# A change to a kernel

A Trainium2 kernel in raw Bass. Each change is traced through the code before it is run; then its result is given, and at the end why.

## The inputs

From the reference program:

~~~python
kernel_name = 'mk_flamingo_gated_d1_seqx_r4_356e8e'
~~~

The reference program's inputs, by name, type and shape:

~~~text
x: float32 [8, 256, 512]
ctx_2048: float32 [8, 256, 512]
g_xattn: float32 [1]
g_ffn: float32 [1]
L0_xattn_theta_w: float32 [128, 256]
L0_xattn_theta_b: float32 [128]
L0_xattn_phi_w: float32 [128, 256]
L0_xattn_phi_b: float32 [128]
L0_xattn_g_w: float32 [128, 256]
L0_xattn_g_b: float32 [128]
L0_xattn_ln_gamma: float32 [128, 512]
L0_xattn_ln_beta: float32 [128, 512]
L0_xattn_out_w: float32 [256, 128]
L0_xattn_out_b: float32 [256]
L0_ffn_Wg: float32 [8, 512, 512]
L0_ffn_Wu: float32 [8, 512, 512]
L0_ffn_Wd: float32 [8, 512, 512]
L0_ffn_Wr: float32 [512, 8]
L0_ffn_temperature: float32 [1]
~~~

## The kernel

This version passes the check below. Parts that the changes do not touch are left out, as marked.

~~~python
import math
from contextlib import ExitStack
import concourse.bass as bass
from concourse import mybir
F32 = mybir.dt.float32
F16 = mybir.dt.float16
U32 = mybir.dt.uint32
ALU = mybir.AluOpType
ACT = mybir.ActivationFunctionType
AX = mybir.AxisListType
ABSMAX = bass.bass_isa.ReduceOp.absmax
P = 128
LN_EPS = 1e-5
GOLDEN_CENTER = 1.0 / math.e
GOLDEN_LOWER = 0.5 - math.log(4.0 / 3.0)
ZONE_LOW = math.log(GOLDEN_LOWER / (1.0 - GOLDEN_LOWER))
EXPONENT_BITS = 0x7F800000
XSCALE = 1024.0
TOP = 2.0 ** 14
TINY = 2.0 ** -100
def build(nc, x, ctx_in, g_xattn, g_ffn, theta_w, theta_b, phi_w, phi_b, g_w, g_b, ln_gamma, ln_beta,
          out_w, out_b, Wg, Wu, Wd, Wr, temperature, out):
    NB, C, T = x.shape
    L = theta_w.shape[0]
    E, D, F = Wg.shape
    CT = C // P
    TT = T // P
    KD = D // P
    KF = F // P
    NT = NB * CT
    TB = 512
    TPB = TB // P
    NBLK = NB * C // TB
    STEPS = E * NBLK
    PAIR = 2 * NBLK
# ... lines 36 to 40 left out
    with ExitStack() as stack:
        def sb(name, shape, dt=F32):
            return stack.enter_context(nc.sbuf_tensor(name, shape, dt))
        def sem(name):
            return stack.enter_context(nc.semaphore(name))
        bank = [stack.enter_context(nc.psum_tensor(f"bank{i}", [P, 512], F32)) for i in range(8)]
# ... lines 47 to 53 left out
        gates = sb("gates", [P, 2])
        inv_temp = sb("inv_temp", [P, 1])
        logits = sb("logits", [P, NT, E])
        mix = sb("mix", [P, NT, E])
        wh1 = sb("wh1", [P, 3, KD, F], F16)
        wl1 = sb("wl1", [P, 3, KD, F], F16)
        def borrowed(of, w, tiles):
            return of[:, w:w + tiles // 2].rearrange("p w k n -> p (w k n)").bitcast(F32) \
                .rearrange("p (j t) -> p j t", t=T)
# ... lines 63 to 105 left out
        total = sb("total", [P, 6, NT])
        rank = sb("rank", [P, NT, E])
        wraw = sb("wraw", [P, 3, KD, F])
        wh = [sb("wh0", [P, 3, KD, F], F16), wh1]
        wl = [sb("wl0", [P, 3, KD, F], F16), wl1]
        silu = sb("silu", [P, 2, TB])
        hbuf = sb("hbuf", [P, KF, TB])
        hh = [sb(f"hh{i}", [P, KF, TB], F16) for i in range(2)]
        hl = [sb(f"hl{i}", [P, KF, TB], F16) for i in range(2)]
        ROUTER, WEIGHTS, HIDDEN = 0, 1, 3
        am = sb("am", [P, 5, 3])
        am_all = sb("am_all", [P, 5, 3])
        pow2 = sb("pow2", [P, 5, 3])
        scale = sb("scale", [P, 5, 3])
        unscale = sb("unscale", [P, 5, 3])
        ham = sb("ham", [P, KF])
# ... lines 122 to 131 left out
        ps_gate = [bank[0], bank[2]]
        ps_up = [bank[1], bank[3]]
        ps_down = [bank[4], bank[5], bank[6], bank[7]]
        const_ready = sem("const_ready")
# ... lines 136 to 142 left out
        projT_ready = sem("projT_ready")
# ... lines 144 to 155 left out
        theta_mm = sem("theta_mm")
# ... lines 157 to 183 left out
        acc_added = sem("acc_added")
# ... lines 185 to 194 left out
        logits_ready = sem("logits_ready")
# ... lines 196 to 200 left out
        route_z = sem("route_z")
        route_exp = sem("route_exp")
        route_step = sem("route_step")
        route_dist = sem("route_dist")
        route_w = sem("route_w")
        mix_ready = sem("mix_ready")
        w_loaded = sem("w_loaded")
        w_am = sem("w_am")
        w_am_all = sem("w_am_all")
        w_scaled = sem("w_scaled")
        wh_ready = sem("wh_ready")
        wl_ready = sem("wl_ready")
        gate_mm = sem("gate_mm")
        up_mm = sem("up_mm")
        silu_ready = sem("silu_ready")
        h_done = sem("h_done")
        ham_done = sem("ham_done")
        h_am = sem("h_am")
        h_am_all = sem("h_am_all")
        h_scaled = sem("h_scaled")
        hh_ready = sem("hh_ready")
        hl_ready = sem("hl_ready")
# ... lines 223 to 226 left out
        PROJ_LOADS, BIAS_LOADS, SMALL_LOADS = 4, 3, 8
        def at(i, turn):
            return isinstance(i, int) and i == turn
        def wait_apart(eng, signal, value):
            if not isinstance(value, int):
                value = eng.snap(value)
            eng.wait_ge(const_ready, 1)
            eng.wait_ge(signal, value)
        block = stack.enter_context(nc.Block())
        LOOP_FROM, LOOP_TO, LAST_TURN = 4, NB - 1, NB + 2
        def turns(eng, turn, after=lambda i: None):
            for i in range(-1, LOOP_FROM):
                turn(i, lambda k, i=i: 0 <= i - k < NB)
            with eng.Fori(LOOP_FROM, LOOP_TO) as i:
                turn(i, lambda k: True)
            for i in range(LOOP_TO, LAST_TURN + 1):
                turn(i, lambda k, i=i: 0 <= i - k < NB)
                after(i)
        def steps(eng, first, turn):
            first()
            with eng.Fori(0, E // 2 - 1) as m:
                for u in range(PAIR):
                    turn(m * PAIR + u, m * 2 + u // NBLK, u, True)
            m = E // 2 - 1
            for u in range(PAIR):
                turn(m * PAIR + u, m * 2 + u // NBLK, u, u < PAIR - 1)
        @block.sync
        def _(sp):
            def load_x(b):
                if not isinstance(b, int) or b >= 1:
                    wait_apart(sp, x_loaded, b * 16)
                sp.dma_start(acc[:, bass.ds(b * CT, CT), :], x_v[b]).then_inc(x_loaded, 16)
            def load_in2(b):
                if not isinstance(b, int) or b >= 1:
                    wait_apart(sp, theta_mm, b)
                    wait_apart(sp, res_ready, b * CT)
                sp.dma_start(in2[:, :, :], ctx_v[b]).then_inc(in2_loaded, 16)
            load_x(0)
            load_in2(0)
            sp.dma_start(proj_raw[:, 0:2, :], theta_w.rearrange("l (k p) -> l k p", p=P)).then_inc(proj_loaded, 16)
            sp.dma_start(proj_raw[:, 2:4, :], phi_w.rearrange("l (k p) -> l k p", p=P)).then_inc(proj_loaded, 16)
            sp.dma_start(proj_raw[:, 4:6, :], g_w.rearrange("l (k p) -> l k p", p=P)).then_inc(proj_loaded, 16)
            sp.dma_start(proj_raw[:, 6:8, :], out_w.rearrange("(k p) l -> p k l", p=P)).then_inc(proj_loaded, 16)
            load_x(1)
            sp.wait_ge(theta_mm, 1)
            for i in range(3):
                sp.dma_start(wraw[:, i], w_v[i][0]).then_inc(w_loaded, 16)
            with sp.Fori(1, NB - 1) as b:
                load_in2(b)
                load_x(b + 1)
            load_in2(NB - 1)
            with sp.Fori(1, E) as e:
                sp.wait_ge(wh_ready, e * 3)
                wait_apart(sp, wl_ready, e * 3)
                for i in range(3):
                    sp.dma_start(wraw[:, i], w_v[i][e]).then_inc(w_loaded, 16)
            for blk in range(NBLK):
                for t in range(TPB):
                    sp.wait_ge(combined, (STEPS - NBLK + blk) * TPB + t + 1)
                    n = blk * TPB + t
                    sp.dma_start(out_v[:, n, :], acc[:, n, :]).then_inc(stored, 16)
            sp.wait_ge(stored, 16 * NT)
        @block.gpsimd
        def _(pool):
            nc.gpsimd.memset(ident[:], 0.0).then_inc(ident_zero, 1)
            nc.gpsimd.memset(mean_w[:], 1.0 / P).then_inc(const_ready, 1)
            nc.gpsimd.memset(neg_half[:], -0.5).then_inc(const_ready, 1)
            pool.wait_ge(ident_zero, 1)
            nc.gpsimd.affine_select(out=ident[:], in_=ident[:], compare_op=ALU.not_equal, fill=1.0, base=0,
                                    pattern=[[-1, P]], channel_multiplier=1).then_inc(const_ready, 1)
            for e in range(E):
                nc.gpsimd.memset(rank[:, :, e], float(E - e)).then_inc(const_ready, 1)
            pool.wait_ge(const_ready, 3)
            def turn(i, has):
                if has(2):
                    pool.wait_ge(veh_ready, i - 2 + 1)
                    nc.gpsimd.tensor_tensor(rstdh[:], veh[:], neg_half[:, 0:1], ALU.pow).then_inc(rstdh_ready, 1)
                if has(0):
                    if at(i, 0):
                        pool.wait_ge(gates_ready, 1)
                        pool.wait_ge(small_loaded, 16 * SMALL_LOADS)
                    if has(1):
                        wait_apart(pool, res_added, i * CT)
                    wait_apart(pool, in2_loaded, i * 16 + 16)
                    for j in range(CT):
                        nc.gpsimd.tensor_scalar(res[:, j], in2[:, j], out_bc[:, j:j + 1], gates[:, 0:1],
                                                ALU.add, ALU.mult).then_inc(res_ready, 1)
                    pool.wait_ge(in1_ready, i * CT + CT)
                    for j in range(CT):
                        pool.wait_ge(res_ready, i * CT + j + 1)
                        a = acc[:, bass.ds(i * CT + j, 1), :].rearrange("p a t -> p (a t)")
                        nc.gpsimd.tensor_tensor(a, a, res[:, j], ALU.add).then_inc(res_added, 1)
                if has(-1):
                    pool.wait_ge(ve1_ready, i + 2)
                    nc.gpsimd.tensor_tensor(rstd1[:], ve1[:], neg_half[:], ALU.pow).then_inc(rstd1_ready, 1)
                if has(2):
                    pool.wait_ge(ve2_ready, i - 2 + 1)
                    nc.gpsimd.tensor_tensor(rstd2[:], ve2[:], neg_half[:], ALU.pow).then_inc(rstd2_ready, 1)
                if at(i, 0):
                    pool.wait_ge(wr_am, 1)
                    nc.gpsimd.partition_all_reduce(am_all[:, ROUTER, 0:1], am[:, ROUTER, 0:1], P, ABSMAX) \
                        .then_inc(wr_am_all, 1)
                if at(i, 1):
                    all_reduce_weights(0, 0)
            def all_reduce_weights(e, par):
                wait_apart(pool, w_am, e * 3 + 3)
                nc.gpsimd.partition_all_reduce(am_all[:, WEIGHTS + par, :], am[:, WEIGHTS + par, :], P, ABSMAX) \
                    .then_inc(w_am_all, 1)
            def all_reduce_hidden(s, hp):
                wait_apart(pool, h_am, s + 1)
                nc.gpsimd.partition_all_reduce(am_all[:, HIDDEN + hp, 0:1], am[:, HIDDEN, 0:1], P, ABSMAX) \
                    .then_inc(h_am_all, 1)
            def step_turn(s, e, u, more):
                if more:
                    all_reduce_hidden(s + 1, (u + 1) % 2)
                if u % NBLK == 0 and not at(e, E - 1):
                    all_reduce_weights(e + 1, (u // NBLK + 1) % 2)
            turns(pool, turn)
            steps(pool, lambda: all_reduce_hidden(0, 0), step_turn)
        def proj_w(which, k):
            return projT[:, 2 * which + k, :]
        @block.scalar
        def _(act):
# ... lines 350 to 364 left out
            def turn(i, has):
# ... lines 366 to 411 left out
                if has(3):
# ... lines 413 to 422 left out
                if at(i, 2):
                    for w in range(3):
                        weights_high(0, 0, w)
            def weights_high(e, par, w):
                act.wait_ge(w_scaled, e + 1)
                nc.scalar.activation(wh[par][:, w], wraw[:, w], ACT.Copy, scale=scale[:, WEIGHTS + par, w:w + 1]) \
                    .then_inc(wh_ready, 1)
            act.wait_ge(bias_loaded, 16 * BIAS_LOADS)
            turns(act, turn)
            act.wait_ge(route_z, 1)
            nc.scalar.activation(plane[:, 1], plane[:, 0], ACT.Exp, scale=-1.0).then_inc(route_exp, 1)
            act.wait_ge(route_dist, 1)
            nc.scalar.activation(plane[:, 4], plane[:, 3], ACT.Exp, scale=-1.0 / 0.1).then_inc(route_exp, 1)
            nc.scalar.activation(plane[:, 5], plane[:, 3], ACT.Exp, scale=-1.0 / 0.3).then_inc(route_exp, 1)
            def silu_of(s, par):
                for f in range(KF):
                    act.wait_ge(gate_mm, s * KF + f + 1)
                    if not isinstance(s, int) or s * KF + f >= 2:
                        act.wait_ge(h_done, s * KF + f - 1)
                    nc.scalar.activation(silu[:, f % 2], ps_gate[f % 2][:], ACT.Silu, scale=unscale[:, WEIGHTS + par, 0:1]) \
                        .then_inc(silu_ready, 1)
            def hidden_high(s, hp):
                act.wait_ge(h_scaled, s + 1)
                nc.scalar.activation(hh[hp][:], hbuf[:], ACT.Copy, scale=scale[:, HIDDEN + hp, 0:1]) \
                    .then_inc(hh_ready, 1)
            def step_turn(s, e, u, more):
                last = at(e, E - 1)
                if more:
                    silu_of(s + 1, (u + 1) // NBLK % 2)
                    hidden_high(s + 1, (u + 1) % 2)
                if u % NBLK == 1 and not last:
                    act.wait_ge(gate_mm, s * KF + KF)
                    for w in range(3):
                        weights_high(e + 1, (u // NBLK + 1) % 2, w)
            steps(act, lambda: (silu_of(0, 0), hidden_high(0, 0)), step_turn)
        @block.vector
        def _(dve):
            def power_scale(slot, n, scaling, turn, extra):
                sl, seen = slice(0, n), turn * 4
                nc.vector.tensor_scalar(am_all[:, slot, sl], am_all[:, slot, sl], TINY, None, ALU.max) \
                    .then_inc(scaling, 1)
                dve.wait_ge(scaling, seen + 1)
                nc.vector.tensor_scalar(pow2[:, slot, sl].bitcast(U32), am_all[:, slot, sl].bitcast(U32),
                                        EXPONENT_BITS, None, ALU.bitwise_and).then_inc(scaling, 1)
                dve.wait_ge(scaling, seen + 2)
                nc.vector.reciprocal(scale[:, slot, sl], pow2[:, slot, sl]).then_inc(scaling, 1)
                nc.vector.tensor_scalar(unscale[:, slot, sl], pow2[:, slot, sl], extra / TOP, None, ALU.mult) \
                    .then_inc(scaling, 1)
                dve.wait_ge(scaling, seen + 4)
                return nc.vector.tensor_scalar(scale[:, slot, sl], scale[:, slot, sl], TOP, None, ALU.mult)
            def router_weights():
                nc.vector.reciprocal(inv_temp[:], gate_raw[:, 2:3]).then_inc(temp_ready, 1)
                nc.vector.tensor_reduce(am[:, 0, 0:1], wr_raw[:].rearrange("p k e -> p (k e)"), AX.X, ALU.max,
                                        apply_absolute_value=True).then_inc(wr_am, 1)
                dve.wait_ge(wr_am_all, 1)
                power_scale(ROUTER, 1, wr_scaling, 0, 1.0 / XSCALE).then_inc(wr_scaled, 1)
                dve.wait_ge(wr_scaled, 1)
                dve.wait_ge(wrh_ready, 1)
                nc.vector.scalar_tensor_tensor(wrl, wr_raw[:], scale[:, ROUTER, 0:1], wrh, ALU.mult,
                                               ALU.subtract).then_inc(wrl_ready, 1)
            def weights_max(e, par):
                dve.wait_ge(w_loaded, e * 48 + 48)
                for w in range(3):
                    nc.vector.tensor_reduce(am[:, WEIGHTS + par, w:w + 1], wraw[:, w].rearrange("p k n -> p (k n)"),
                                            AX.X, ALU.max, apply_absolute_value=True).then_inc(w_am, 1)
            def weights_scale(e, par):
                dve.wait_ge(w_am_all, e + 1)
                power_scale(WEIGHTS + par, 3, w_scaling, e, 1.0 / XSCALE).then_inc(w_scaled, 1)
            def weights_low(e, par, which=(0, 1, 2)):
                dve.wait_ge(w_scaled, e + 1)
                for w in which:
                    dve.wait_ge(wh_ready, e * 3 + w + 1)
                    nc.vector.scalar_tensor_tensor(
                        wl[par][:, w].rearrange("p k n -> p (k n)"), wraw[:, w].rearrange("p k n -> p (k n)"),
                        scale[:, WEIGHTS + par, w:w + 1], wh[par][:, w].rearrange("p k n -> p (k n)"),
                        ALU.mult, ALU.subtract).then_inc(wl_ready, 1)
            def turn(i, has):
                if has(2):
                    dve.wait_ge(var_mm, i - 1)
                    nc.vector.tensor_scalar(veh[:], ps_var, LN_EPS, None, ALU.add).then_inc(veh_ready, 1)
                    if has(3):
                        dve.wait_ge(hid_ready, i - 2)
# ... lines 505 to 517 left out
                if has(0):
                    for j in range(TT):
                        dve.wait_ge(score_mm, i * TT + j + 1)
                        nc.vector.tensor_reduce(nmax[:, j:j + 1], ps_score[j][:], AX.X, ALU.max,
                                                negate=True).then_inc(rowmax_ready, 1)
                if has(-1):
                    wait_apart(dve, x_loaded, i * 16 + 32)
# ... lines 525 to 544 left out
                if has(-1):
# ... lines 546 to 548 left out
                    for j in range(CT):
                        a = acc[:, bass.ds((i + 1) * CT + j, 1), :].rearrange("p a t -> p (a t)")
                        nc.vector.tensor_scalar(in1[:, j], a, mv1[:, j, 0:1], rstd1[:, j:j + 1], ALU.subtract,
                                                ALU.mult).then_inc(in1_ready, 1)
                if has(1):
                    dve.wait_ge(mu_mm, i)
                    nc.vector.tensor_copy(muh[:], ps_mu).then_inc(mu_read, 1)
                    dve.wait_ge(mu_read, i * 2 - 1)
                    nc.vector.tensor_tensor(dh[:], mvh[:, 0:1], muh[:], ALU.subtract).then_inc(mu_read, 1)
                    dve.wait_ge(mu_read, i * 2)
                    nc.vector.scalar_tensor_tensor(vh[:], dh[:], dh[:], mvh[:, 1:2], ALU.mult, ALU.add) \
# ... lines 560 to 596 left out
                if at(i, 1):
                    weights_max(0, 0)
                if at(i, 2):
                    weights_scale(0, 0)
                if at(i, 3):
                    weights_low(0, 0, (0, 1))
                if at(i, NB):
                    weights_low(0, 0, (2,))
            turns(dve, turn)
            count = [0]
            def link(ins):
                count[0] += 1
                ins.then_inc(route_step, 1)
                dve.wait_ge(route_step, count[0])
            def per_token(n):
                return total[:, n, :].unsqueeze(2).broadcast_to([P, NT, E])
            Z, EXPZ, INH, DIST, W, FB, T1, T2, M1, M2 = range(10)
            pl = [plane[:, n] for n in range(10)]
            dve.wait_ge(logits_ready, NB)
            dve.wait_ge(const_ready, 3 + E)
            nc.vector.tensor_scalar(pl[Z], logits[:], unscale[:, ROUTER, 0:1], inv_temp[:], ALU.mult, ALU.mult) \
                .then_inc(route_z, 1)
            dve.wait_ge(route_exp, 1)
            link(nc.vector.tensor_scalar(pl[EXPZ], pl[EXPZ], 1.0, None, ALU.add))
            link(nc.vector.reciprocal(pl[INH], pl[EXPZ]))
            link(nc.vector.tensor_scalar(pl[T2], pl[INH], GOLDEN_CENTER, None, ALU.subtract))
            nc.vector.scalar_tensor_tensor(pl[DIST], pl[T2], -1.0, pl[T2], ALU.mult, ALU.max) \
                .then_inc(route_dist, 1)
            dve.wait_ge(route_z, 1)
            link(nc.vector.tensor_scalar(pl[T1], pl[Z], ZONE_LOW, None, ALU.is_ge))
            link(nc.vector.scalar_tensor_tensor(pl[T1], pl[Z], 0.0, pl[T1], ALU.is_le, ALU.mult))
            dve.wait_ge(route_exp, 3)
            link(nc.vector.tensor_tensor(pl[W], pl[W], pl[T1], ALU.mult))
            link(nc.vector.reduce_sum(total[:, 0, :], pl[W], AX.X))
            link(nc.vector.tensor_scalar(total[:, 0, :], total[:, 0, :], 1e-8, None, ALU.is_lt))
            link(nc.vector.tensor_copy(pl[T1], pl[FB]))
            for m in (M1, M2):
# ... lines 634 to 639 left out
            link(nc.vector.tensor_tensor(pl[M1], pl[M1], pl[M2], ALU.add))
            link(nc.vector.tensor_tensor(pl[FB], pl[FB], pl[M1], ALU.mult))
            link(nc.vector.reduce_sum(total[:, 1, :], pl[FB], AX.X))
            link(nc.vector.tensor_scalar(total[:, 1, :], total[:, 1, :], 1e-8, None, ALU.max))
            link(nc.vector.reciprocal(total[:, 2, :], total[:, 1, :]))
            link(nc.vector.tensor_tensor(pl[FB], pl[FB], per_token(2), ALU.mult))
            link(nc.vector.tensor_tensor(pl[FB], pl[FB], per_token(0), ALU.mult))
            link(nc.vector.tensor_scalar(total[:, 3, :], total[:, 0, :], -1.0, 1.0, ALU.mult, ALU.add))
            link(nc.vector.tensor_tensor(pl[W], pl[W], per_token(3), ALU.mult))
            link(nc.vector.tensor_tensor(pl[W], pl[W], pl[FB], ALU.add))
            link(nc.vector.reduce_sum(total[:, 1, :], pl[W], AX.X))
            link(nc.vector.tensor_scalar(total[:, 1, :], total[:, 1, :], 1e-8, None, ALU.max))
            link(nc.vector.reciprocal(total[:, 2, :], total[:, 1, :]))
            link(nc.vector.tensor_scalar(total[:, 2, :], total[:, 2, :], gates[:, 1:2], None, ALU.mult))
            nc.vector.tensor_tensor(mix[:], pl[W], per_token(2), ALU.mult).then_inc(mix_ready, 1)
            dve.wait_ge(mix_ready, 1)
            def hidden(s, par):
                for f in range(KF):
                    if f == 0 and (not isinstance(s, int) or s >= 1):
                        dve.wait_ge(hh_ready, s)
                        dve.wait_ge(hl_ready, s)
                    dve.wait_ge(up_mm, s * KF + f + 1)
                    dve.wait_ge(silu_ready, s * KF + f + 1)
                    nc.vector.scalar_tensor_tensor(hbuf[:, f], ps_up[f % 2][:], unscale[:, WEIGHTS + par, 1:2],
                                                   silu[:, f % 2], ALU.mult, ALU.mult).then_inc(h_done, 1)
                    dve.wait_ge(h_done, s * KF + f + 1)
                    nc.vector.tensor_reduce(ham[:, f:f + 1], hbuf[:, f], AX.X, ALU.max,
                                            apply_absolute_value=True).then_inc(ham_done, 1)
                dve.wait_ge(ham_done, s * KF + KF)
                nc.vector.tensor_reduce(am[:, HIDDEN, 0:1], ham[:], AX.X, ALU.max).then_inc(h_am, 1)
            def hidden_split(s, hp):
                dve.wait_ge(h_am_all, s + 1)
                power_scale(HIDDEN + hp, 1, h_scaling, s, XSCALE).then_inc(h_scaled, 1)
                dve.wait_ge(h_scaled, s + 1)
                dve.wait_ge(hh_ready, s + 1)
                nc.vector.scalar_tensor_tensor(
                    hl[hp][:].rearrange("p k n -> p (k n)"), hbuf[:].rearrange("p k n -> p (k n)"),
                    scale[:, HIDDEN + hp, 0:1], hh[hp][:].rearrange("p k n -> p (k n)"), ALU.mult, ALU.subtract) \
                    .then_inc(hl_ready, 1)
            def combine(s, e, u):
                hp, par, blk = u % 2, u // NBLK % 2, u % NBLK
                ei = slice(e, e + 1) if isinstance(e, int) else bass.ds(e, 1)
                nc.vector.tensor_scalar(coef[:, hp], mix[:, blk * TPB:(blk + 1) * TPB, ei].rearrange("p a e -> p (a e)"),
                                        unscale[:, HIDDEN + hp, 0:1], unscale[:, WEIGHTS + par, 2:3], ALU.mult, ALU.mult) \
                    .then_inc(coef_ready, 1)
                dve.wait_ge(coef_ready, s + 1)
                for t in range(TPB):
                    dve.wait_ge(down_mm, s * TPB + t + 1)
                    a = acc[:, blk * TPB + t, :]
                    nc.vector.scalar_tensor_tensor(a, ps_down[t][:], coef[:, hp, t:t + 1], a, ALU.mult, ALU.add) \
                        .then_inc(combined, 1)
            def first():
                hidden(0, 0)
                hidden_split(0, 0)
            def step_turn(s, e, u, more):
                last = at(e, E - 1)
                local, other = u % NBLK, (u // NBLK + 1) % 2
                if more:
                    hidden(s + 1, (u + 1) // NBLK % 2)
                if local == 1 and not last:
                    weights_scale(e + 1, other)
                if more:
                    hidden_split(s + 1, (u + 1) % 2)
                combine(s, e, u)
                if local == 0 and not last:
                    weights_max(e + 1, other)
                if local == 1 and not last:
                    weights_low(e + 1, other)
            steps(dve, first, step_turn)
        @block.tensor
        def _(pe):
            pe.wait_ge(const_ready, 3)
            pe.wait_ge(proj_loaded, 16 * PROJ_LOADS)
            for n in range(2):
# ... lines 714 to 716 left out
            pe.wait_ge(projT_ready, 2)
            def turn(i, has):
# ... lines 719 to 762 left out
                if has(0):
# ... lines 764 to 785 left out
                if has(2):
                    pe.wait_ge(hid_ready, i - 1)
                    for j in range(CT):
# ... lines 789 to 792 left out
                        if has(3):
                            pe.wait_ge(acc_added, (i - 3) * CT + j + 1)
                        nc.tensor.matmul(ps_out[j][:], out_wT(j), hid[:], start=True, stop=True).then_inc(out_mm, 1)
                if has(3):
# ... lines 797 to 813 left out
            def out_wT(j):
                return projT[:, 6 + j, :]
            def gate_up(s, e, blk, par, tiles=range(KF)):
                tok = slice(blk * TB, (blk + 1) * TB)
                if blk == 0:
                    pe.wait_ge(wh_ready, e * 3 + 3)
                    pe.wait_ge(wl_ready, e * 3 + 3)
                for f in tiles:
                    cols = slice(f * P, (f + 1) * P)
                    for w, ps, done, used in ((0, ps_gate, gate_mm, silu_ready), (1, ps_up, up_mm, h_done)):
                        if not isinstance(s, int) or s * KF + f >= 2:
                            pe.wait_ge(used, s * KF + f - 1)
                        for k in range(KD):
                            a, b = wh[par][:, w, k, cols], wl[par][:, w, k, cols]
                            nc.tensor.matmul(ps[f % 2][:], a, xh[:, k, tok], start=(k == 0), stop=False)
                            nc.tensor.matmul(ps[f % 2][:], a, xl[:, k, tok], start=False, stop=False)
                            last = nc.tensor.matmul(ps[f % 2][:], b, xh[:, k, tok], start=False, stop=(k == KD - 1))
                        last.then_inc(done, 1)
            def down(s, hp, par):
                if at(s, STEPS - 1):
                    pe.wait_ge(combined, s * TPB)
                pe.wait_ge(hh_ready, s + 1)
                pe.wait_ge(hl_ready, s + 1)
                for t in range(TPB):
                    rows = slice(t * P, (t + 1) * P)
                    for k in range(KF):
                        a, b = hh[hp][:, k, rows], hl[hp][:, k, rows]
                        nc.tensor.matmul(ps_down[t][:], a, wh[par][:, 2, k, :], start=(k == 0), stop=False)
                        nc.tensor.matmul(ps_down[t][:], a, wl[par][:, 2, k, :], start=False, stop=False)
                        last = nc.tensor.matmul(ps_down[t][:], b, wh[par][:, 2, k, :], start=False,
                                                stop=(k == KF - 1))
                    last.then_inc(down_mm, 1)
            def step_turn(s, e, u, more):
                if more:
                    n = u + 1
                    gate_up(s + 1, e + (1 if n % NBLK == 0 else 0), n % NBLK, n // NBLK % 2)
                down(s, u % 2, u // NBLK % 2)
            def after(i):
                if at(i, NB):
                    pe.wait_ge(exp_done, NB * TT)
                    gate_up(0, 0, 0, 0, range(0, 1))
                if at(i, NB + 1):
                    pe.wait_ge(acc_added, NB * CT)
                    gate_up(0, 0, 0, 0, range(1, 2))
            turns(pe, turn, after)
            steps(pe, lambda: gate_up(0, 0, 0, 0, range(2, KF)), step_turn)
_INS = ['x', 'ctx_2048', 'g_xattn', 'g_ffn', 'L0_xattn_theta_w', 'L0_xattn_theta_b', 'L0_xattn_phi_w',
# ... lines 861 to 863 left out
def kernel(**inputs):
# ... lines 865 to 869 left out
    for name in _INS:
        a = _np.ascontiguousarray(inputs[name])
        arrays[f"in_{name}_dram"] = a
        args.append(nc.dram_tensor(f"in_{name}_dram", a.shape, mybir.dt.from_np(a.dtype), kind="ExternalInput").ap())
    args.append(nc.dram_tensor("out_0_dram", inputs['x'].shape, F32, kind="ExternalOutput").ap())
# ... lines 875 to 878 left out
~~~

## The check

Each version is built for the chip and then run in the instruction-level simulator with its race detector on. The run must end, and the outputs must be finite and agree with the reference within bounds. A version can fail by a data race, a semaphore race, a deadlock, NaN or inf, wrong values, a read of memory that it has not written, or a refusal by the build. The simulator fills memory that was never written with NaN and refuses most reads of bytes that still belong to an earlier tile. The race detector takes semaphore waits and drains, with what follows from them, as order. Queue order serves between TensorE's matmuls and transposes, except in the row-tile case below; on another engine it does not order a compute instruction's write after an earlier compute instruction's read, whatever the distance. It also counts as data races, when nothing orders them, two engines on one PSUM bank and 32-partition quadrant, reads included; two matmuls from different row tiles of one tiling mode into one bank and quadrant; and two Pool instructions in which different Q7 cores both read or both write the same 16 partitions, the cores being counted from each operand's start partition. A wait on an engine's compute instruction covers its earlier compute instructions. Most reads of SBUF or PSUM bytes last written under another tensor's name are refused, padding included.

## Change 1, to the kernel above

~~~diff
--- before.py
+++ after.py
@@ -202,7 +202,6 @@
         route_exp = sem("route_exp")
         route_step = sem("route_step")
         route_dist = sem("route_dist")
-        route_w = sem("route_w")
         mix_ready = sem("mix_ready")
         w_loaded = sem("w_loaded")
         w_am = sem("w_am")
@@ -242,13 +241,13 @@
             for i in range(LOOP_TO, LAST_TURN + 1):
                 turn(i, lambda k, i=i: 0 <= i - k < NB)
                 after(i)
-        def steps(eng, first, turn):
+        def steps(eng, first, turn, done=0):
             first()
             with eng.Fori(0, E // 2 - 1) as m:
-                for u in range(PAIR):
-                    turn(m * PAIR + u, m * 2 + u // NBLK, u, True)
+                for u in range(done, done + PAIR):
+                    turn(m * PAIR + u, m * 2 + u // NBLK, u % PAIR, True)
             m = E // 2 - 1
-            for u in range(PAIR):
+            for u in range(done, PAIR):
                 turn(m * PAIR + u, m * 2 + u // NBLK, u, u < PAIR - 1)
         @block.sync
         def _(sp):
@@ -268,10 +267,11 @@
             sp.dma_start(proj_raw[:, 4:6, :], g_w.rearrange("l (k p) -> l k p", p=P)).then_inc(proj_loaded, 16)
             sp.dma_start(proj_raw[:, 6:8, :], out_w.rearrange("(k p) l -> p k l", p=P)).then_inc(proj_loaded, 16)
             load_x(1)
-            sp.wait_ge(theta_mm, 1)
+            load_in2(1)
+            load_x(2)
             for i in range(3):
                 sp.dma_start(wraw[:, i], w_v[i][0]).then_inc(w_loaded, 16)
-            with sp.Fori(1, NB - 1) as b:
+            with sp.Fori(2, NB - 1) as b:
                 load_in2(b)
                 load_x(b + 1)
             load_in2(NB - 1)
@@ -316,6 +316,8 @@
                         pool.wait_ge(res_ready, i * CT + j + 1)
                         a = acc[:, bass.ds(i * CT + j, 1), :].rearrange("p a t -> p (a t)")
                         nc.gpsimd.tensor_tensor(a, a, res[:, j], ALU.add).then_inc(res_added, 1)
+                if at(i, LOOP_TO):
+                    first_weights_low(1)
                 if has(-1):
                     pool.wait_ge(ve1_ready, i + 2)
                     nc.gpsimd.tensor_tensor(rstd1[:], ve1[:], neg_half[:], ALU.pow).then_inc(rstd1_ready, 1)
@@ -326,8 +328,19 @@
                     pool.wait_ge(wr_am, 1)
                     nc.gpsimd.partition_all_reduce(am_all[:, ROUTER, 0:1], am[:, ROUTER, 0:1], P, ABSMAX) \
                         .then_inc(wr_am_all, 1)
-                if at(i, 1):
+                if at(i, 2):
                     all_reduce_weights(0, 0)
+                if at(i, 3):
+                    first_weights_low(0)
+                if at(i, NB):
+                    first_weights_low(2)
+            def first_weights_low(w):
+                pool.wait_ge(w_scaled, 1)
+                pool.wait_ge(wh_ready, w + 1)
+                nc.gpsimd.scalar_tensor_tensor(
+                    wl[0][:, w].rearrange("p k n -> p (k n)"), wraw[:, w].rearrange("p k n -> p (k n)"),
+                    scale[:, WEIGHTS, w:w + 1], wh[0][:, w].rearrange("p k n -> p (k n)"),
+                    ALU.mult, ALU.subtract).then_inc(wl_ready, 1)
             def all_reduce_weights(e, par):
                 wait_apart(pool, w_am, e * 3 + 3)
                 nc.gpsimd.partition_all_reduce(am_all[:, WEIGHTS + par, :], am[:, WEIGHTS + par, :], P, ABSMAX) \
@@ -409,6 +422,8 @@
                     if has(1):
                         act.wait_ge(tx_mm, i)
                     nc.scalar.copy(gx[:].rearrange("p a l -> p (a l)"), ps_gx[:]).then_inc(gx_ready, 1)
+                if at(i, 3):
+                    weights_high(0, 0, 0)
                 if has(3):
                     for m in range(2):
                         act.wait_ge(xT_mm, (i - 3) * 2 + m + 1)
@@ -420,27 +435,33 @@
                     act.wait_ge(wr_scaled, 1)
                     nc.scalar.activation(wrh, wr_raw[:], ACT.Copy, scale=scale[:, ROUTER, 0:1]) \
                         .then_inc(wrh_ready, 1)
-                if at(i, 2):
-                    for w in range(3):
-                        weights_high(0, 0, w)
+                if at(i, 3):
+                    weights_high(0, 0, 1)
+                if at(i, LOOP_TO):
+                    weights_high(0, 0, 2)
             def weights_high(e, par, w):
                 act.wait_ge(w_scaled, e + 1)
                 nc.scalar.activation(wh[par][:, w], wraw[:, w], ACT.Copy, scale=scale[:, WEIGHTS + par, w:w + 1]) \
                     .then_inc(wh_ready, 1)
+            def silu_of(s, par, f):
+                act.wait_ge(gate_mm, s * KF + f + 1)
+                if not isinstance(s, int) or s * KF + f >= 2:
+                    act.wait_ge(h_done, s * KF + f - 1)
+                nc.scalar.activation(silu[:, f % 2], ps_gate[f % 2][:], ACT.Silu, scale=unscale[:, WEIGHTS + par, 0:1]) \
+                    .then_inc(silu_ready, 1)
+            def after(i):
+                if at(i, NB):
+                    silu_of(0, 0, 0)
+                    silu_of(0, 0, 1)
+                if at(i, NB + 1):
+                    silu_of(0, 0, 2)
             act.wait_ge(bias_loaded, 16 * BIAS_LOADS)
-            turns(act, turn)
+            turns(act, turn, after)
             act.wait_ge(route_z, 1)
             nc.scalar.activation(plane[:, 1], plane[:, 0], ACT.Exp, scale=-1.0).then_inc(route_exp, 1)
             act.wait_ge(route_dist, 1)
             nc.scalar.activation(plane[:, 4], plane[:, 3], ACT.Exp, scale=-1.0 / 0.1).then_inc(route_exp, 1)
             nc.scalar.activation(plane[:, 5], plane[:, 3], ACT.Exp, scale=-1.0 / 0.3).then_inc(route_exp, 1)
-            def silu_of(s, par):
-                for f in range(KF):
-                    act.wait_ge(gate_mm, s * KF + f + 1)
-                    if not isinstance(s, int) or s * KF + f >= 2:
-                        act.wait_ge(h_done, s * KF + f - 1)
-                    nc.scalar.activation(silu[:, f % 2], ps_gate[f % 2][:], ACT.Silu, scale=unscale[:, WEIGHTS + par, 0:1]) \
-                        .then_inc(silu_ready, 1)
             def hidden_high(s, hp):
                 act.wait_ge(h_scaled, s + 1)
                 nc.scalar.activation(hh[hp][:], hbuf[:], ACT.Copy, scale=scale[:, HIDDEN + hp, 0:1]) \
@@ -448,13 +469,14 @@
             def step_turn(s, e, u, more):
                 last = at(e, E - 1)
                 if more:
-                    silu_of(s + 1, (u + 1) // NBLK % 2)
+                    for f in range(KF):
+                        silu_of(s + 1, (u + 1) // NBLK % 2, f)
                     hidden_high(s + 1, (u + 1) % 2)
                 if u % NBLK == 1 and not last:
                     act.wait_ge(gate_mm, s * KF + KF)
                     for w in range(3):
                         weights_high(e + 1, (u // NBLK + 1) % 2, w)
-            steps(act, lambda: (silu_of(0, 0), hidden_high(0, 0)), step_turn)
+            steps(act, lambda: (silu_of(0, 0, 3), hidden_high(0, 0)), step_turn)
         @block.vector
         def _(dve):
             def power_scale(slot, n, scaling, turn, extra):
@@ -480,22 +502,41 @@
                 dve.wait_ge(wrh_ready, 1)
                 nc.vector.scalar_tensor_tensor(wrl, wr_raw[:], scale[:, ROUTER, 0:1], wrh, ALU.mult,
                                                ALU.subtract).then_inc(wrl_ready, 1)
-            def weights_max(e, par):
-                dve.wait_ge(w_loaded, e * 48 + 48)
-                for w in range(3):
+            def weights_max(e, par, which=(0, 1, 2)):
+                for w in which:
+                    dve.wait_ge(w_loaded, (e * 3 + w + 1) * 16)
                     nc.vector.tensor_reduce(am[:, WEIGHTS + par, w:w + 1], wraw[:, w].rearrange("p k n -> p (k n)"),
                                             AX.X, ALU.max, apply_absolute_value=True).then_inc(w_am, 1)
             def weights_scale(e, par):
                 dve.wait_ge(w_am_all, e + 1)
                 power_scale(WEIGHTS + par, 3, w_scaling, e, 1.0 / XSCALE).then_inc(w_scaled, 1)
-            def weights_low(e, par, which=(0, 1, 2)):
+            def weights_low(e, par):
                 dve.wait_ge(w_scaled, e + 1)
-                for w in which:
+                for w in range(3):
                     dve.wait_ge(wh_ready, e * 3 + w + 1)
                     nc.vector.scalar_tensor_tensor(
                         wl[par][:, w].rearrange("p k n -> p (k n)"), wraw[:, w].rearrange("p k n -> p (k n)"),
                         scale[:, WEIGHTS + par, w:w + 1], wh[par][:, w].rearrange("p k n -> p (k n)"),
                         ALU.mult, ALU.subtract).then_inc(wl_ready, 1)
+            def hidden(s, par, f):
+                if f == 0 and (not isinstance(s, int) or s >= 1):
+                    dve.wait_ge(hh_ready, s)
+                    dve.wait_ge(hl_ready, s)
+                dve.wait_ge(up_mm, s * KF + f + 1)
+                dve.wait_ge(silu_ready, s * KF + f + 1)
+                nc.vector.scalar_tensor_tensor(hbuf[:, f], ps_up[f % 2][:], unscale[:, WEIGHTS + par, 1:2],
+                                               silu[:, f % 2], ALU.mult, ALU.mult).then_inc(h_done, 1)
+                dve.wait_ge(h_done, s * KF + f + 1)
+                nc.vector.tensor_reduce(ham[:, f:f + 1], hbuf[:, f], AX.X, ALU.max,
+                                        apply_absolute_value=True).then_inc(ham_done, 1)
+                if f == KF - 1:
+                    dve.wait_ge(ham_done, s * KF + KF)
+                    nc.vector.tensor_reduce(am[:, HIDDEN, 0:1], ham[:], AX.X, ALU.max).then_inc(h_am, 1)
+            def after(i):
+                if at(i, NB):
+                    hidden(0, 0, 0)
+                if at(i, NB + 1):
+                    hidden(0, 0, 2)
             def turn(i, has):
                 if has(2):
                     dve.wait_ge(var_mm, i - 1)
@@ -515,11 +556,15 @@
                     dve.wait_ge(z1_done, i - 1)
                     nc.vector.scalar_tensor_tensor(z[:], z[:], rstdh[:], beta[:], ALU.mult, ALU.add) \
                         .then_inc(z2_done, 1)
+                if at(i, NB + 1):
+                    hidden(0, 0, 1)
                 if has(0):
                     for j in range(TT):
                         dve.wait_ge(score_mm, i * TT + j + 1)
                         nc.vector.tensor_reduce(nmax[:, j:j + 1], ps_score[j][:], AX.X, ALU.max,
                                                 negate=True).then_inc(rowmax_ready, 1)
+                if at(i, 3):
+                    weights_scale(0, 0)
                 if has(-1):
                     wait_apart(dve, x_loaded, i * 16 + 32)
                     for j in range(CT):
@@ -595,14 +640,10 @@
                     dve.wait_ge(small_loaded, 16 * SMALL_LOADS)
                     router_weights()
                 if at(i, 1):
-                    weights_max(0, 0)
+                    weights_max(0, 0, (0, 1))
                 if at(i, 2):
-                    weights_scale(0, 0)
-                if at(i, 3):
-                    weights_low(0, 0, (0, 1))
-                if at(i, NB):
-                    weights_low(0, 0, (2,))
-            turns(dve, turn)
+                    weights_max(0, 0, (2,))
+            turns(dve, turn, after)
             count = [0]
             def link(ins):
                 count[0] += 1
@@ -612,61 +653,51 @@
                 return total[:, n, :].unsqueeze(2).broadcast_to([P, NT, E])
             Z, EXPZ, INH, DIST, W, FB, T1, T2, M1, M2 = range(10)
             pl = [plane[:, n] for n in range(10)]
-            dve.wait_ge(logits_ready, NB)
-            dve.wait_ge(const_ready, 3 + E)
-            nc.vector.tensor_scalar(pl[Z], logits[:], unscale[:, ROUTER, 0:1], inv_temp[:], ALU.mult, ALU.mult) \
-                .then_inc(route_z, 1)
-            dve.wait_ge(route_exp, 1)
-            link(nc.vector.tensor_scalar(pl[EXPZ], pl[EXPZ], 1.0, None, ALU.add))
-            link(nc.vector.reciprocal(pl[INH], pl[EXPZ]))
-            link(nc.vector.tensor_scalar(pl[T2], pl[INH], GOLDEN_CENTER, None, ALU.subtract))
-            nc.vector.scalar_tensor_tensor(pl[DIST], pl[T2], -1.0, pl[T2], ALU.mult, ALU.max) \
-                .then_inc(route_dist, 1)
-            dve.wait_ge(route_z, 1)
-            link(nc.vector.tensor_scalar(pl[T1], pl[Z], ZONE_LOW, None, ALU.is_ge))
-            link(nc.vector.scalar_tensor_tensor(pl[T1], pl[Z], 0.0, pl[T1], ALU.is_le, ALU.mult))
-            dve.wait_ge(route_exp, 3)
-            link(nc.vector.tensor_tensor(pl[W], pl[W], pl[T1], ALU.mult))
-            link(nc.vector.reduce_sum(total[:, 0, :], pl[W], AX.X))
-            link(nc.vector.tensor_scalar(total[:, 0, :], total[:, 0, :], 1e-8, None, ALU.is_lt))
-            link(nc.vector.tensor_copy(pl[T1], pl[FB]))
-            for m in (M1, M2):
+            def route_distances():
+                dve.wait_ge(logits_ready, NB)
+                dve.wait_ge(const_ready, 3 + E)
+                nc.vector.tensor_scalar(pl[Z], logits[:], unscale[:, ROUTER, 0:1], inv_temp[:], ALU.mult, ALU.mult) \
+                    .then_inc(route_z, 1)
+                dve.wait_ge(route_exp, 1)
+                link(nc.vector.tensor_scalar(pl[EXPZ], pl[EXPZ], 1.0, None, ALU.add))
+                link(nc.vector.reciprocal(pl[INH], pl[EXPZ]))
+                link(nc.vector.tensor_scalar(pl[T2], pl[INH], GOLDEN_CENTER, None, ALU.subtract))
+                nc.vector.scalar_tensor_tensor(pl[DIST], pl[T2], -1.0, pl[T2], ALU.mult, ALU.max) \
+                    .then_inc(route_dist, 1)
+            def route_zone():
+                dve.wait_ge(route_z, 1)
+                link(nc.vector.tensor_scalar(pl[T1], pl[Z], ZONE_LOW, None, ALU.is_ge))
+                link(nc.vector.scalar_tensor_tensor(pl[T1], pl[Z], 0.0, pl[T1], ALU.is_le, ALU.mult))
+                dve.wait_ge(route_exp, 3)
+                link(nc.vector.tensor_tensor(pl[W], pl[W], pl[T1], ALU.mult))
+                link(nc.vector.reduce_sum(total[:, 0, :], pl[W], AX.X))
+                link(nc.vector.tensor_scalar(total[:, 0, :], total[:, 0, :], 1e-8, None, ALU.is_lt))
+                link(nc.vector.tensor_copy(pl[T1], pl[FB]))
+            def route_top(m):
                 link(nc.vector.tensor_reduce(total[:, 1, :], pl[T1], AX.X, ALU.max))
                 link(nc.vector.tensor_tensor(pl[T2], pl[T1], per_token(1), ALU.is_ge))
                 link(nc.vector.tensor_tensor(pl[T2], pl[T2], rank[:], ALU.mult))
                 link(nc.vector.tensor_reduce(total[:, 2, :], pl[T2], AX.X, ALU.max))
                 link(nc.vector.tensor_tensor(pl[m], pl[T2], per_token(2), ALU.is_equal))
                 link(nc.vector.scalar_tensor_tensor(pl[T1], pl[m], -2.0, pl[T1], ALU.mult, ALU.add))
-            link(nc.vector.tensor_tensor(pl[M1], pl[M1], pl[M2], ALU.add))
-            link(nc.vector.tensor_tensor(pl[FB], pl[FB], pl[M1], ALU.mult))
-            link(nc.vector.reduce_sum(total[:, 1, :], pl[FB], AX.X))
-            link(nc.vector.tensor_scalar(total[:, 1, :], total[:, 1, :], 1e-8, None, ALU.max))
-            link(nc.vector.reciprocal(total[:, 2, :], total[:, 1, :]))
-            link(nc.vector.tensor_tensor(pl[FB], pl[FB], per_token(2), ALU.mult))
-            link(nc.vector.tensor_tensor(pl[FB], pl[FB], per_token(0), ALU.mult))
-            link(nc.vector.tensor_scalar(total[:, 3, :], total[:, 0, :], -1.0, 1.0, ALU.mult, ALU.add))
-            link(nc.vector.tensor_tensor(pl[W], pl[W], per_token(3), ALU.mult))
-            link(nc.vector.tensor_tensor(pl[W], pl[W], pl[FB], ALU.add))
-            link(nc.vector.reduce_sum(total[:, 1, :], pl[W], AX.X))
-            link(nc.vector.tensor_scalar(total[:, 1, :], total[:, 1, :], 1e-8, None, ALU.max))
-            link(nc.vector.reciprocal(total[:, 2, :], total[:, 1, :]))
-            link(nc.vector.tensor_scalar(total[:, 2, :], total[:, 2, :], gates[:, 1:2], None, ALU.mult))
-            nc.vector.tensor_tensor(mix[:], pl[W], per_token(2), ALU.mult).then_inc(mix_ready, 1)
-            dve.wait_ge(mix_ready, 1)
-            def hidden(s, par):
-                for f in range(KF):
-                    if f == 0 and (not isinstance(s, int) or s >= 1):
-                        dve.wait_ge(hh_ready, s)
-                        dve.wait_ge(hl_ready, s)
-                    dve.wait_ge(up_mm, s * KF + f + 1)
-                    dve.wait_ge(silu_ready, s * KF + f + 1)
-                    nc.vector.scalar_tensor_tensor(hbuf[:, f], ps_up[f % 2][:], unscale[:, WEIGHTS + par, 1:2],
-                                                   silu[:, f % 2], ALU.mult, ALU.mult).then_inc(h_done, 1)
-                    dve.wait_ge(h_done, s * KF + f + 1)
-                    nc.vector.tensor_reduce(ham[:, f:f + 1], hbuf[:, f], AX.X, ALU.max,
-                                            apply_absolute_value=True).then_inc(ham_done, 1)
-                dve.wait_ge(ham_done, s * KF + KF)
-                nc.vector.tensor_reduce(am[:, HIDDEN, 0:1], ham[:], AX.X, ALU.max).then_inc(h_am, 1)
+            def route_fallback():
+                link(nc.vector.tensor_tensor(pl[M1], pl[M1], pl[M2], ALU.add))
+                link(nc.vector.tensor_tensor(pl[FB], pl[FB], pl[M1], ALU.mult))
+                link(nc.vector.reduce_sum(total[:, 1, :], pl[FB], AX.X))
+                link(nc.vector.tensor_scalar(total[:, 1, :], total[:, 1, :], 1e-8, None, ALU.max))
+                link(nc.vector.reciprocal(total[:, 2, :], total[:, 1, :]))
+                link(nc.vector.tensor_tensor(pl[FB], pl[FB], per_token(2), ALU.mult))
+                link(nc.vector.tensor_tensor(pl[FB], pl[FB], per_token(0), ALU.mult))
+            def route_mix():
+                link(nc.vector.tensor_scalar(total[:, 3, :], total[:, 0, :], -1.0, 1.0, ALU.mult, ALU.add))
+                link(nc.vector.tensor_tensor(pl[W], pl[W], per_token(3), ALU.mult))
+                link(nc.vector.tensor_tensor(pl[W], pl[W], pl[FB], ALU.add))
+                link(nc.vector.reduce_sum(total[:, 1, :], pl[W], AX.X))
+                link(nc.vector.tensor_scalar(total[:, 1, :], total[:, 1, :], 1e-8, None, ALU.max))
+                link(nc.vector.reciprocal(total[:, 2, :], total[:, 1, :]))
+                link(nc.vector.tensor_scalar(total[:, 2, :], total[:, 2, :], gates[:, 1:2], None, ALU.mult))
+                nc.vector.tensor_tensor(mix[:], pl[W], per_token(2), ALU.mult).then_inc(mix_ready, 1)
+                dve.wait_ge(mix_ready, 1)
             def hidden_split(s, hp):
                 dve.wait_ge(h_am_all, s + 1)
                 power_scale(HIDDEN + hp, 1, h_scaling, s, XSCALE).then_inc(h_scaled, 1)
@@ -689,13 +720,27 @@
                     nc.vector.scalar_tensor_tensor(a, ps_down[t][:], coef[:, hp, t:t + 1], a, ALU.mult, ALU.add) \
                         .then_inc(combined, 1)
             def first():
-                hidden(0, 0)
+                route_distances()
+                hidden(0, 0, 3)
+                route_zone()
                 hidden_split(0, 0)
+                hidden(1, 0, 0)
+                route_top(M1)
+                hidden(1, 0, 1)
+                route_top(M2)
+                hidden(1, 0, 2)
+                route_fallback()
+                hidden(1, 0, 3)
+                hidden_split(1, 1)
+                route_mix()
+                combine(0, 0, 0)
+                weights_max(1, 1)
             def step_turn(s, e, u, more):
                 last = at(e, E - 1)
                 local, other = u % NBLK, (u // NBLK + 1) % 2
                 if more:
-                    hidden(s + 1, (u + 1) // NBLK % 2)
+                    for f in range(KF):
+                        hidden(s + 1, (u + 1) // NBLK % 2, f)
                 if local == 1 and not last:
                     weights_scale(e + 1, other)
                 if more:
@@ -705,7 +750,7 @@
                     weights_max(e + 1, other)
                 if local == 1 and not last:
                     weights_low(e + 1, other)
-            steps(dve, first, step_turn)
+            steps(dve, first, step_turn, 1)
         @block.tensor
         def _(pe):
             pe.wait_ge(const_ready, 3)
@@ -714,7 +759,7 @@
                 for a in range(4):
                     last = nc.tensor.transpose(ps_tr[n][:, a * P:(a + 1) * P], proj_raw[:, 4 * n + a, :], ident[:])
                 last.then_inc(projT_mm, 1)
-            pe.wait_ge(projT_ready, 2)
+            pe.wait_ge(projT_ready, 1)
             def turn(i, has):
                 if has(0):
                     pe.wait_ge(in2_loaded, i * 16 + 16)
@@ -760,6 +805,8 @@
                         pe.wait_ge(probT_odd if j % 2 else probT_even, (i - 1) * 2 + j // 2 + 1)
                         last = nc.tensor.matmul(ps_tx[:], gx[:, j, :], probT[:, j], start=(j == 0), stop=(j == TT - 1))
                     last.then_inc(tx_mm, 1)
+                if at(i, 0):
+                    pe.wait_ge(projT_ready, 2)
                 if has(0):
                     pe.wait_ge(exp_done, i * TT + 1)
                     for j in range(TT):
@@ -792,6 +839,8 @@
                             pe.wait_ge(gx_ready, i + 1)
                         if has(3):
                             pe.wait_ge(acc_added, (i - 3) * CT + j + 1)
+                        if at(i, NB + 1):
+                            pe.wait_ge(h_done, 2)
                         nc.tensor.matmul(ps_out[j][:], out_wT(j), hid[:], start=True, stop=True).then_inc(out_mm, 1)
                 if has(3):
                     pe.wait_ge(xl_ready, (i - 2) * 2)
@@ -816,8 +865,8 @@
             def gate_up(s, e, blk, par, tiles=range(KF)):
                 tok = slice(blk * TB, (blk + 1) * TB)
                 if blk == 0:
-                    pe.wait_ge(wh_ready, e * 3 + 3)
-                    pe.wait_ge(wl_ready, e * 3 + 3)
+                    pe.wait_ge(wh_ready, e * 3 + 2)
+                    pe.wait_ge(wl_ready, e * 3 + 2)
                 for f in tiles:
                     cols = slice(f * P, (f + 1) * P)
                     for w, ps, done, used in ((0, ps_gate, gate_mm, silu_ready), (1, ps_up, up_mm, h_done)):
@@ -829,9 +878,13 @@
                             nc.tensor.matmul(ps[f % 2][:], a, xl[:, k, tok], start=False, stop=False)
                             last = nc.tensor.matmul(ps[f % 2][:], b, xh[:, k, tok], start=False, stop=(k == KD - 1))
                         last.then_inc(done, 1)
-            def down(s, hp, par):
+            def down(s, e, u):
+                hp, par = u % 2, u // NBLK % 2
                 if at(s, STEPS - 1):
                     pe.wait_ge(combined, s * TPB)
+                if u % NBLK == 0:
+                    pe.wait_ge(wh_ready, e * 3 + 3)
+                    pe.wait_ge(wl_ready, e * 3 + 3)
                 pe.wait_ge(hh_ready, s + 1)
                 pe.wait_ge(hl_ready, s + 1)
                 for t in range(TPB):
@@ -847,16 +900,19 @@
                 if more:
                     n = u + 1
                     gate_up(s + 1, e + (1 if n % NBLK == 0 else 0), n % NBLK, n // NBLK % 2)
-                down(s, u % 2, u // NBLK % 2)
+                down(s, e, u)
             def after(i):
-                if at(i, NB):
+                if at(i, NB - 1):
                     pe.wait_ge(exp_done, NB * TT)
                     gate_up(0, 0, 0, 0, range(0, 1))
+                if at(i, NB):
+                    pe.wait_ge(acc_added, (NB - 1) * CT)
+                    gate_up(0, 0, 0, 0, range(1, 2))
                 if at(i, NB + 1):
-                    pe.wait_ge(acc_added, NB * CT)
-                    gate_up(0, 0, 0, 0, range(1, 2))
+                    gate_up(0, 0, 0, 0, range(2, 3))
             turns(pe, turn, after)
-            steps(pe, lambda: gate_up(0, 0, 0, 0, range(2, KF)), step_turn)
+            pe.wait_ge(acc_added, NB * CT)
+            steps(pe, lambda: gate_up(0, 0, 0, 0, range(3, KF)), step_turn)
 _INS = ['x', 'ctx_2048', 'g_xattn', 'g_ffn', 'L0_xattn_theta_w', 'L0_xattn_theta_b', 'L0_xattn_phi_w',
         'L0_xattn_phi_b', 'L0_xattn_g_w', 'L0_xattn_g_b', 'L0_xattn_ln_gamma', 'L0_xattn_ln_beta',
         'L0_xattn_out_w', 'L0_xattn_out_b', 'L0_ffn_Wg', 'L0_ffn_Wu', 'L0_ffn_Wd', 'L0_ffn_Wr',
~~~

### Trace

**Step 1. Hunks in order.**
- Semaphore `route_w` is removed. No printed line uses it.
- `steps` gains `done`; index `u` runs from `done` and is passed on as `u % PAIR`.
- sync: `load_in2(1)` and `load_x(2)` move ahead of the first `wraw` loads, and the `theta_mm` wait goes.
- Pool: `first_weights_low(w)` is added at turns 3, `LOOP_TO` and NB. `all_reduce_weights(0, 0)` moves to turn 2.
- ACT: `weights_high` is spread over turns 3 and `LOOP_TO`. `silu_of` works per f, with f = 0, 1, 2 in `after`.
- DVE: `weights_max` takes `which` and waits per slice on `w_loaded`. `hidden` works per f. Routing is split up and mixed with steps 0 and 1.
- PE: the `projT_ready` wait is split, `h_done` 2 comes before `ps_out` at NB+1, `gate_up` waits for 2 weight slices, `down` waits for the third, and `gate_up` tiles start a turn earlier.

**Step 2. `steps(..., done=1)`.** In the loop u runs 1..PAIR. At u = PAIR the call is `turn(m*PAIR+PAIR, m*2+2, 0, True)`, which is step (m+1)*PAIR of expert 2(m+1). The tail covers u = 1..PAIR-1. With step 0 done by `first`, steps 1..STEPS-1 each occur once. `first` must then hold step 0's work: `hidden(1)`, `hidden_split(1,1)`, `combine(0,0,0)`, `weights_max(1,1)`. It does, in the order of `step_turn`.

**Step 3. sync order.** `load_in2(1)` waits for `theta_mm` 1 and `res_ready` CT. Both come from turn 0 of PE and Pool, which need no weights. `load_x(2)` waits for `x_loaded` 32, so loads 0 and 1 have landed. Then three DMAs are issued with no wait between them: `sp.dma_start(wraw[:, i], w_v[i][0]).then_inc(w_loaded, 16)`. The deferred loads cannot close a cycle, as DVE first needs them at the end of turn 1.

**Step 4. `w_loaded` counts.** Can a wait for one slice be met by another slice's increments? The old reader was `dve.wait_ge(w_loaded, e * 48 + 48)`, the full sum of all DMAs so far. The new one is `dve.wait_ge(w_loaded, (e * 3 + w + 1) * 16)`. For e = 0 it waits for 16, then 32, then 48.

All three DMAs may be in flight when DVE waits for 16. Each adds its 16 in parts as its SDMA engines finish. The Trainium skill's "DMA: Bandwidth & Descriptors" says completion is not FIFO per issuing engine, and that two DMAs in flight sharing one semaphore let a wait pass before the earlier has landed. Value 16 can be 12 from `wraw[:, 0]` and 4 from `wraw[:, 1]`, or 16 from `wraw[:, 2]` alone. The `tensor_reduce` over `wraw[:, 0]` then reads bytes whose write nothing orders before it.

Does another line order the loads? Between the three `dma_start` lines sync has no wait. DVE at turn 1 has waited on `x_loaded`, which is another semaphore and covers no weight DMA. Nothing closes it. By contrast, `load_x` has `wait_apart(sp, x_loaded, b * 16)` before each later load on `x_loaded`, so there only one increment at a time is outstanding. `proj_loaded`, `bias_loaded` and `small_loaded` are waited for in full. The same fault recurs for every e: sync waits for `wh_ready` and `wl_ready` at e*3, then issues three loads, and DVE waits for e*48+16.

**Step 5. Weight chain for expert 0.** `w_am` reaches 2 at DVE turn 1 and 3 at turn 2. Pool waits for 3 at the end of its turn 2, and DVE waits for `w_am_all` 1 in turn 3. ACT's `weights_high(0,0,0)` in turn 3 waits for `w_scaled` 1. DVE gives this after its turn 3 row maxima, which need `score_mm`. The ACT and PE lines around it are partly left out, but no cycle shows. Pool's `first_weights_low(0)` waits for `wh_ready` 1, slice 1 for 2 and slice 2 for 3. ACT produces them at turns 3, 3 and `LOOP_TO`, before Pool's use at NB.

**Step 6. Pool operands.** `wl`, `wraw`, `wh` and `scale` are SBUF, all of 128 partitions, so no PSUM operand appears. The Trainium skill does not say that this two-operation form is barred from Pool. The two engines incrementing `wl_ready` are apart: DVE's first increment is for expert 1, after sync reloaded `wraw`, which waited for `wl_ready` 3.

**Step 7. `gate_up` with two slices.** It reads w = 0 and 1 only, so `wh_ready` and `wl_ready` at e*3+2 suffice. `down` reads slice 2 and waits for e*3+3 at `u % NBLK == 0`. Later blocks follow on the PE queue.

**Step 8. Early tiles.** PE `after(NB-1)` writes tile 0 and `after(NB)` tile 1. ACT's silu 0 and 1 come in `after(NB)`. DVE's `hidden(0,0,0)` is in `after(NB)`, and f = 1 is in turn NB+1 before the rest. PE waits for `h_done` 2 before `ps_out`. Its producers need `up_mm` 2 and `silu_ready` 2, already issued. Tile 2 waits for `silu_ready` 1 and `h_done` 1, and tile 3 for 2 and 2. The bank aliases of `ps_out`, `ps_score` and others are in lines left out, so they stay unjudged.

**Step 9. Routing interleave.** ACT runs its three exponentials before silu 3. DVE runs `route_distances` before `hidden(0,0,3)`, so both advance. `route_zone` waits for `route_exp` 3 before it reads W and FB. `hidden(1,0,0)` rewrites `ham` only after `h_am_all` 1. `mix` is complete before `combine(0,0,0)`.

**Step 10. `ps_down` reuse.** Could `down(1)` overwrite banks before `combine(0)` reads them? It follows `gate_up(2)`, whose tile f = 2 waits for `h_done` 2*KF+1. DVE gives that in `hidden(2)`, after `combine(0)`. Ordered.

**Step 11. Weighing.** The found fault is the partial wait on `w_loaded` with three DMAs outstanding on one semaphore. It is met at DVE turn 1, before the other new accesses. The wait itself can be met by different increments, so a semaphore race should be reported ahead of the dependent data race on `wraw`. Deadlock, bounds and values raise nothing in the printed lines. The forecast is a semaphore race at `dve.wait_ge(w_loaded, (e * 3 + w + 1) * 16)`.

Verdict before the run: it fails with a semaphore race (chance of passing: 10 in 100).

### Result

The version was refused by the build.

~~~text
ValueError: I-253: Engine Pool is invalid for TensorScalarPtr instruction. Must be DVE. A scalar_tensor_tensor runs only on the Vector engine (DVE), and the compiler refuses the program. Use nc.vector.scalar_tensor_tensor
  line 357, in _: turns(pool, turn)
  line 238, in turns: turn(i, lambda k, i=i: 0 <= i - k < NB)
  line 334, in turn: first_weights_low(0)
  line 340, in first_weights_low: nc.gpsimd.scalar_tensor_tensor(
~~~

## Trying a fix

The message names `nc.gpsimd.scalar_tensor_tensor(` in `first_weights_low`, first reached from `first_weights_low(0)` at Pool's turn 3: that form runs only on DVE. Change 1 set it off by moving expert 0's low halves to Pool; step 6 let it through. No other printed Pool line uses the form. A repair must supply `wraw * scale - wh` by operations Pool takes: `tensor_scalar`, then `tensor_tensor`, with a semaphore between. `wraw[:, w]` can hold the product, since DVE's maximum and ACT's high half were read earlier and sync reloads it only after `wl_ready` 3. Moving the work back to DVE would undo the aim. The refusal also hides step 4's fault, three loads counted on one `w_loaded`; one semaphore per slice mends it and keeps the slice waits.

~~~diff
--- before.py
+++ after.py
@@ -204,5 +204,6 @@
         route_dist = sem("route_dist")
         mix_ready = sem("mix_ready")
-        w_loaded = sem("w_loaded")
+        w_loaded = [sem(f"w_loaded{i}") for i in range(3)]
+        low_scaled = sem("low_scaled")
         w_am = sem("w_am")
         w_am_all = sem("w_am_all")
@@ -271,5 +272,5 @@
             load_x(2)
             for i in range(3):
-                sp.dma_start(wraw[:, i], w_v[i][0]).then_inc(w_loaded, 16)
+                sp.dma_start(wraw[:, i], w_v[i][0]).then_inc(w_loaded[i], 16)
             with sp.Fori(2, NB - 1) as b:
                 load_in2(b)
@@ -280,5 +281,5 @@
                 wait_apart(sp, wl_ready, e * 3)
                 for i in range(3):
-                    sp.dma_start(wraw[:, i], w_v[i][e]).then_inc(w_loaded, 16)
+                    sp.dma_start(wraw[:, i], w_v[i][e]).then_inc(w_loaded[i], 16)
             for blk in range(NBLK):
                 for t in range(TPB):
@@ -338,8 +339,9 @@
                 pool.wait_ge(w_scaled, 1)
                 pool.wait_ge(wh_ready, w + 1)
-                nc.gpsimd.scalar_tensor_tensor(
-                    wl[0][:, w].rearrange("p k n -> p (k n)"), wraw[:, w].rearrange("p k n -> p (k n)"),
-                    scale[:, WEIGHTS, w:w + 1], wh[0][:, w].rearrange("p k n -> p (k n)"),
-                    ALU.mult, ALU.subtract).then_inc(wl_ready, 1)
+                raw = wraw[:, w].rearrange("p k n -> p (k n)")
+                nc.gpsimd.tensor_scalar(raw, raw, scale[:, WEIGHTS, w:w + 1], None, ALU.mult).then_inc(low_scaled, 1)
+                pool.wait_ge(low_scaled, w + 1)
+                nc.gpsimd.tensor_tensor(wl[0][:, w].rearrange("p k n -> p (k n)"), raw,
+                                        wh[0][:, w].rearrange("p k n -> p (k n)"), ALU.subtract).then_inc(wl_ready, 1)
             def all_reduce_weights(e, par):
                 wait_apart(pool, w_am, e * 3 + 3)
@@ -505,5 +507,5 @@
             def weights_max(e, par, which=(0, 1, 2)):
                 for w in which:
-                    dve.wait_ge(w_loaded, (e * 3 + w + 1) * 16)
+                    dve.wait_ge(w_loaded[w], (e + 1) * 16)
                     nc.vector.tensor_reduce(am[:, WEIGHTS + par, w:w + 1], wraw[:, w].rearrange("p k n -> p (k n)"),
                                             AX.X, ALU.max, apply_absolute_value=True).then_inc(w_am, 1)
~~~

Both new Pool operations have printed counterparts on Pool, and the calls come in the order 0, 1, 2, so `low_scaled` reaches `w + 1`. The scale is a power of two, so the product should match. Each slice semaphore has one load outstanding, and the next waits for `wl_ready`. New risks are the mixed fp32 and fp16 operands on Pool and three more semaphores. PSUM aliases in left-out lines could still show a race; a pass is more likely than not. Chance of passing: 70 in 100.

The patched version passed the check.

The run confirms that Pool accepts the split and that its values agree; it was not run on a chip. The patch cures the refusal and keeps the work on Pool, giving up the raw `wraw[:, w]` and adding one wait per slice. The cause overstates that moving this work back to DVE "would undo the aim": only that part would go. No run tests the slice semaphores alone. With one `w_loaded` for three loads in flight, the increments that a partial wait is not meant to count would be ordered neither after that wait nor after the increments that it is meant to count, so the per-slice waits need them.

## Why change 1 failed

The engine alone decides the case: the build accepts `scalar_tensor_tensor` on DVE and nowhere else, whatever memory its operands lie in. Before the change, `weights_low` did the same arithmetic through `nc.vector`, so the expert 0 slices met the rule. The calls for slices 1 and 2, at `LOOP_TO` and NB, would have been refused as well.

On a chip. The build refuses this version, so no program exists and nothing reaches a chip.

The trace in hindsight. Step 6 went wrong. It checked the memory and partitions of the Pool operands and took the lack of a known bar as leave to use the form. The printed code gave a warning, though not the rule: in the starting kernel's printed lines the form appears on `nc.vector` alone, while Pool computes with `tensor_tensor`, `tensor_scalar`, `memset`, `affine_select` and `partition_all_reduce`.

Step 11 repeated the omission by ranking only failures of a run. A build refusal comes before any of them.

Step 4's hazard, partial waits on `w_loaded` with three DMAs outstanding, agrees with "DMA: Bandwidth & Descriptors", but no run reached it. The patched version does not have it, since each slice has its own semaphore. Step 8 is loose in placing `hidden(0, 0, 1)` "before the rest" of turn NB+1: it follows `has(2)` work.

To carry over. When a change moves a compute instruction to another engine, check that the instruction itself is allowed there, as well as its operands. `scalar_tensor_tensor` is accepted on DVE only, and a build refusal ranks before any race.
